# A change to a kernel

A Trainium2 kernel in raw Bass. Each change is traced through the code before it is run; then its result is given, and at the end why.

## The inputs

The reference program's inputs, by name, type and shape:

~~~text
dense_ctx: float32 [512, 16]
ids: int32 [512, 40]
tbl_0: float32 [1000, 64]
tbl_1: float32 [1000, 64]
tbl_2: float32 [1250, 64]
tbl_3: float32 [1000, 64]
tbl_4: float32 [1000, 64]
tbl_5: float32 [125000, 64]
tbl_6: float32 [12500, 64]
tbl_7: float32 [1000, 64]
tbl_8: float32 [12500, 64]
tbl_9: float32 [125000, 64]
tbl_10: float32 [125000, 64]
tbl_11: float32 [12500, 64]
tbl_12: float32 [1000, 64]
tbl_13: float32 [1000, 64]
tbl_14: float32 [1250, 64]
tbl_15: float32 [1250, 64]
tbl_16: float32 [12500, 64]
tbl_17: float32 [1000, 64]
tbl_18: float32 [12500, 64]
tbl_19: float32 [12500, 64]
tbl_20: float32 [1250, 64]
tbl_21: float32 [1000, 64]
tbl_22: float32 [1000, 64]
tbl_23: float32 [1000, 64]
tbl_24: float32 [12500, 64]
tbl_25: float32 [1250, 64]
tbl_26: float32 [1000, 64]
tbl_27: float32 [1250, 64]
tbl_28: float32 [1000, 64]
tbl_29: float32 [1000, 64]
tbl_30: float32 [1000, 64]
tbl_31: float32 [1000, 64]
tbl_32: float32 [1000, 64]
tbl_33: float32 [1000, 64]
tbl_34: float32 [1250, 64]
tbl_35: float32 [1250, 64]
tbl_36: float32 [1000, 64]
tbl_37: float32 [1000, 64]
tbl_38: float32 [12500, 64]
tbl_39: float32 [1000, 64]
W_top1: float32 [796, 512]
b_top1: float32 [512]
W_top2: float32 [512, 256]
b_top2: float32 [256]
W_top3: float32 [256, 1]
L0_rec_W: float32 [780, 64, 64]
~~~

## The kernel

This version passes the check below.

~~~python
from contextlib import ExitStack
import numpy as np
import concourse.bass as bass
from concourse import mybir
ALU = mybir.AluOpType
ACT = mybir.ActivationFunctionType
F32 = mybir.dt.float32
I32 = mybir.dt.int32
P = 128
B = 512
BT = B // P
F = 40
D = 64
NP = F // 2
N_DENSE = 16
N1, N2 = 512, 256
M1, M2 = N1 // P, N2 // P
ONE_HOT_PAIRS = (0, 2, 4, 6)
ONE_HOT_FIELDS = (0, 1, 3, 4, 7, 12, 13, 17)
TABLE_ROWS = 1000
TK = 8
KEPT = ((1, 3, 5, 7), (8, 9, 10, 11))
KEPT_PAIRS = KEPT[0] + KEPT[1]
ROWS_FROM = (8, 16)
ROW_PROD_SLOTS = (4, 2)
ROW_W_SLOTS = 2
ROW_SUMS = 16
ROW_EVERY = 2.0
CHUNK = 8
W_SLOTS = 4
Y_SLOTS = 3
G_UNITS = 8
ROW_SLOTS = 4
ROUND = 4
ROW_LAG = 2
BANK_ROUNDS = 8
SUM_LAG = 3
MIX_SLOTS = 2
LEAD = 5
EARLY_JOBS = {0: [("look", 0), ("look", 2), ("turn", 1)], 3: [("look", 4), ("turn", 3)], 11: [("turn", 5)],
              16: [("look", 6)]}
EARLY_PAIRS = 7
TK_STEP = 2
TK_STEPS = TK // TK_STEP
ROWS_AT = {0: [(n, i) for n in range(2) for i in range(TK_STEPS)] + [(2, 0), (2, 1)], 1: [(2, 2)], 2: [(2, 3)],
           4: [(3, 0)], 7: [(3, 1)], 10: [(3, 2)], 13: [(3, 3)]}
PARTIAL_PAIRS = 2
PARTIAL_EVERY = 4
SPACER = 128
PACED_FROM = 12
def plan_order():
    one_hot, others = list(ONE_HOT_FIELDS), [f for f in range(F) if f not in ONE_HOT_FIELDS]
    return [(one_hot if p // 2 in ONE_HOT_PAIRS else others).pop(0) for p in range(F)]
ORDER = plan_order()
GATHERED = [k for k in range(NP) if k not in ONE_HOT_PAIRS]
def plan_units():
    units = []
    for k in range(1, NP):
        own = [("cross", m, k) for m in range(k) if not any(k >= ROWS_FROM[q] and m in KEPT[q] for q in range(2))]
        if k % 4 == 3:
            own.insert(min(k, 6), ("inner", k // 4))
        units += own
    start = units.index(("cross", 0, ROWS_FROM[0]))
    behind = [[] for _ in units]
    for i in range(BT * (NP - ROWS_FROM[0])):
        k, bt = ROWS_FROM[0] + i // BT, i % BT
        behind[max(start + int(ROW_EVERY * i), units.index(("cross", 0, k)) + 2 * bt)].append(("rows", k, bt, 0))
    for k in range(ROWS_FROM[1], NP):
        for bt in range(BT):
            behind[units.index(("cross", 0, k)) + 2 * bt + 1].append(("rows", k, bt, 1))
    units = [u for unit, more in zip(units, behind) for u in [unit] + more]
    return units, {k: units.index(("cross", 0, k)) for k in range(1, NP)}
UNITS, FIRST = plan_units()
STEPS = len(UNITS)
SUMMED = [s for s, u in enumerate(UNITS) if u[0] != "rows"]
ROWED, ROWED_POOL = ([s for s, u in enumerate(UNITS) if u[0] == "rows" and u[3] == q] for q in range(2))
NUMBER = {s: n for units in (SUMMED, ROWED, ROWED_POOL) for n, s in enumerate(units)}
CHUNKS = -(-len(SUMMED) // CHUNK)
ROUNDS = -(-len(SUMMED) // ROUND)
EARLY_BANKS = 2 * PARTIAL_PAIRS
ROW_BANKS = (EARLY_BANKS - 1, EARLY_BANKS + 1)
BANKS = EARLY_BANKS + 3
ROW_GROUPS = NP - ROWS_FROM[0]
GROUPS_IN_BANK = P // ROW_SUMS
LAST_UNITS = len(SUMMED) - ROUND * (ROUNDS - 1)
DENSE_ROW = 16
Z_TURN_AT = ROWED[BT * GROUPS_IN_BANK - 1] + 8
assert STEPS == 195 and ROUNDS == EARLY_BANKS * BANK_ROUNDS + 1 and LAST_UNITS == ROUND - 1
assert ROW_SUMS * (NP - ROWS_FROM[0] + NP - ROWS_FROM[1]) == 2 * P
INNER_AT = {u[1]: s for s, u in enumerate(UNITS) if u[0] == "inner"}
def pairs_of(s):
    unit = UNITS[s]
    if unit[0] == "cross":
        _, m, k = unit
        return [(h, h, hh, 2 * m + h, 2 * k + hh) for h in range(2) for hh in range(2)]
    a = 4 * unit[1]
    return [(n % 2, n // 2, n % 2 ^ n // 2, 2 * (a + n) + n % 2, 2 * (a + n) + 1 - n % 2) for n in range(4)]
def w_columns(s, bank, half):
    at = bank if UNITS[s][0] == "inner" else half
    return slice(D * at, D * at + D)
def bank_of_round(r):
    return (0, 1, 2, EARLY_BANKS, BANKS - 1)[r // BANK_ROUNDS]
def z_row(s, bank, half):
    r, u = divmod(NUMBER[s], ROUND)
    return bank_of_round(r), 32 * u + 4 * (r % BANK_ROUNDS) + 2 * bank + half
def row_pairs(k, q):
    return [(h, 2 * n + hh, 2 * k + h, 2 * m + hh) for h in range(2) for n, m in enumerate(KEPT[q]) for hh in range(2)]
def row_sum(k, q, h, n):
    return ROW_SUMS * (k - ROWS_FROM[q] + ROW_GROUPS * q) + ROW_SUMS // 2 * h + n
ROW_UNITS = [(k, q) for q in range(2) for k in range(ROWS_FROM[q], NP)]
def plan_jobs():
    jobs_at = [[] for _ in range(STEPS)]
    for at, jobs in EARLY_JOBS.items():
        jobs_at[at] += jobs
    for k in range(EARLY_PAIRS, NP):
        jobs_at[FIRST[k] - LEAD].append(("turn", k))
    for q, s in INNER_AT.items():
        jobs_at[max(FIRST[4 * q + 3], s - 6)].append(("mix", q))
    for pair in range(PARTIAL_PAIRS):
        at = SUMMED[ROUND * BANK_ROUNDS * (2 + pair) - 1] + SUM_LAG + 3
        if pair == 1:
            at = max(at, Z_TURN_AT + 4)
        for m in range(M1):
            while any(job[0] == "turn" for jobs in jobs_at[at - PARTIAL_EVERY + 1:at + PARTIAL_EVERY] for job in jobs):
                at += 1
            jobs_at[at].append(("partial", pair, m))
            at += PARTIAL_EVERY
    jobs_at[Z_TURN_AT].append(("z_turn", 0))
    jobs_at[STEPS - 2].append(("z_turn", 1))
    return jobs_at
JOBS_AT = plan_jobs()
JOBS = [job for at in JOBS_AT for job in at]
TURNS = [job for job in JOBS if job[0] != "mix"]
TURN_SEQ = {job: n for n, job in enumerate(TURNS)}
EARLY_TURNS = sum(job[0] != "mix" for job in JOBS_AT[0])
TURN_BANK = [2 * Y_SLOTS - n if n < EARLY_TURNS else 2 * Y_SLOTS for n in range(len(TURNS))]
ON_DVE = [job[0] == "partial" and job[1] > 0 for job in TURNS]
LOOKS = [job[1] for job in TURNS if job[0] == "look"]
def plan_row_groups():
    at = []
    for k, q in ROW_UNITS:
        j, units = k - ROWS_FROM[q], (ROWED, ROWED_POOL)[q]
        free = units[BT * (j - ROW_W_SLOTS + 1) - 1] if j >= ROW_W_SLOTS else FIRST[EARLY_PAIRS - 1 if q == 0 else ROWS_FROM[1] - 2]
        at.append(max(c for c in range(CHUNKS) if c < W_SLOTS or SUMMED[CHUNK * (c - W_SLOTS + 1) - 1] <= free))
    return at
ROW_GROUP_AT = plan_row_groups()
assert LOOKS == list(ONE_HOT_PAIRS)
def round_at(s):
    last = s - SUM_LAG
    if last >= 0 and UNITS[last][0] != "rows" and NUMBER[last] % ROUND == ROUND - 1:
        return NUMBER[last] // ROUND
    return None
def last_of_round(r):
    return SUMMED[min(ROUND * r + ROUND, len(SUMMED)) - 1]
def dlrm_tower(nc, ids, ids_one_hot, row_numbers, small_tables, tables, dense_t, w_units, w_rows, w1, b1, w2, b2, w3, out):
    ctx = ExitStack()
    with ctx:
        def sb(name, shape, dt=F32):
            return ctx.enter_context(nc.sbuf_tensor(name, shape, dt))
        def ps(name, shape):
            return ctx.enter_context(nc.psum_tensor(name, shape, F32))
        def sem(name):
            return ctx.enter_context(nc.semaphore(name))
        ids_sb = sb("ids_sb", [P, BT, F], I32)
        ident = sb("ident", [P, P])
        selector = sb("selector", [P, 62])
        rows = sb("rows", [P, ROW_SLOTS, BT, 2 * D])
        kept = sb("kept", [P, 2, BT, 4, 2 * D])
        x = sb("x", [P, NP, B])
        numbers = sb("numbers", [P, TK])
        w_sb = sb("w_sb", [P, W_SLOTS, CHUNK * P])
        prod = sb("prod", [P, 2 * G_UNITS, B])
        z_sb = sb("z_sb", [P, BANKS, B])
        w3_sb = sb("w3_sb", [P, M2])
        b1_sb = sb("b1_sb", [P, M1])
        b2_sb = sb("b2_sb", [P, M2])
        x_mix = sb("x_mix", [P, MIX_SLOTS, 2, B])
        spacer = sb("spacer", [P, SPACER])
        with nc.sbuf_tensor("one_hot", [P, 2, TK, B], F32) as one_hot, \
                nc.sbuf_tensor("table", [P, len(LOOKS), 2, TK, D], F32) as table:
            pass
        row_prod = [sb("row_prod", [P, ROW_PROD_SLOTS[0], 2, B]), sb("row_prod_pool", [P, ROW_PROD_SLOTS[1], 2, B])]
        w_rows_sb = sb("w_rows_sb", [P, 2, ROW_W_SLOTS, B])
        z_rows = sb("z_rows", [P, BT, 2 * P])
        w1_sb = sb("w1_sb", [P, BANKS, N1])
        w2_sb = sb("w2_sb", [P, M1, N2])
        partial_sb = sb("partial_sb", [P, M1 - 1, B])
        partial = [partial_sb[:, m, :] for m in range(M1 - 1)] + [z_sb[:, 0, :]]
        ids_all = x[:, NP - 2 * len(LOOKS):NP, :].bitcast(I32)
        h1_sb = prod[:, 0:M1, :]
        h2_sb = prod[:, M1:M1 + M2, :]
        y_sb = prod[0:1, M1 + M2, :]
        y_ps = ps("y_ps", [P, Y_SLOTS, 2, B])
        z_ps = ps("z_ps", [P, B])
        t_ps = ps("t_ps", [P, B])[:]
        def turn_ps(n):
            bank = TURN_BANK[n]
            return t_ps if bank == 2 * Y_SLOTS else y_ps[:, bank // 2, bank % 2, :]
        h1_ps = [y_ps[:, m // 2, m % 2, :] for m in range(M1)]
        h2_ps = [y_ps[:, 2, m, :] for m in range(M2)]
        out_ps = t_ps[0:1, :]
        ids_loaded = sem("ids_loaded")
        gathered = [sem(f"gathered{s}") for s in range(len(KEPT_PAIRS) + ROW_SLOTS)]
        w_rows_loaded = [[sem(f"w_rows_loaded{q}_{s}") for s in range(ROW_W_SLOTS)] for q in range(2)]
        w_loaded = [sem(f"w_loaded{s}") for s in range(W_SLOTS)]
        table_loaded = [sem(f"table_loaded{n}") for n in range(len(LOOKS))]
        looked_loaded = [sem(f"looked_loaded{n}") for n in range(len(LOOKS))]
        numbers_loaded = sem("numbers_loaded")
        w1_loaded = sem("w1_loaded")
        mlp_loaded = sem("mlp_loaded")
        dense_loaded = sem("dense_loaded")
        ident_zeroed = sem("ident_zeroed")
        ident_ready = sem("ident_ready")
        spaced = sem("spaced")
        selector_zeroed = sem("selector_zeroed")
        selector_ready = sem("selector_ready")
        z_zeroed = sem("z_zeroed")
        one_hot_made = sem("one_hot_made")
        one_hot_used = sem("one_hot_used")
        turned = sem("turned")
        turn_on_act = sem("turn_on_act")
        turn_on_dve = sem("turn_on_dve")
        mixed = sem("mixed")
        y_ready = sem("y_ready")
        prod_ready = sem("prod_ready")
        round_summed = sem("round_summed")
        rows_summed = sem("rows_summed")
        rows_halved = sem("rows_halved")
        rows_by_pool = sem("rows_by_pool")
        z_saved = sem("z_saved")
        h1_summed = sem("h1_summed")
        h1_added = sem("h1_added")
        h1_ready = sem("h1_ready")
        h2_summed = sem("h2_summed")
        h2_ready = sem("h2_ready")
        out_summed = sem("out_summed")
        out_ready = sem("out_ready")
        out_stored = sem("out_stored")
        def rows_of(n):
            kept_pairs = len(KEPT_PAIRS)
            if n < kept_pairs:
                return n, 1
            return kept_pairs + (n - kept_pairs) % ROW_SLOTS, (n - kept_pairs) // ROW_SLOTS + 1
        def rows_ap(n, bt):
            place, _ = rows_of(n)
            if n < len(KEPT_PAIRS):
                return kept[:, place // 4, bt, place % 4, :]
            return rows[:, place - len(KEPT_PAIRS), bt, :]
        def wait_turn_done(eng, n):
            if ON_DVE[n]:
                eng.wait_ge(turn_on_dve, sum(ON_DVE[:n + 1]))
            else:
                eng.wait_ge(turn_on_act, n + 1 - sum(ON_DVE[:n + 1]))
        def wait_x(eng, k):
            wait_turn_done(eng, TURN_SEQ["look" if k in ONE_HOT_PAIRS else "turn", k])
        block = ctx.enter_context(nc.Block())
        @block.sync
        def _(sp):
            def load_weights(c):
                if c >= W_SLOTS:
                    sp.wait_ge(y_ready, SUMMED[CHUNK * (c - W_SLOTS + 1) - 1] + 1)
                sp.dma_start(w_sb[:, c % W_SLOTS, :], w_units[c]).then_inc(w_loaded[c % W_SLOTS], 16)
            def load_row_weights(n):
                k, q = ROW_UNITS[n]
                j, units = k - ROWS_FROM[q], (ROWED, ROWED_POOL)[q]
                if j >= ROW_W_SLOTS:
                    sp.wait_ge(y_ready, units[BT * (j - ROW_W_SLOTS + 1) - 1] + 1)
                else:
                    sp.wait_ge(turned, TURN_SEQ["look", LOOKS[-1]] + 1)
                sp.dma_start(w_rows_sb[:, q, j % ROW_W_SLOTS, :],
                             w_rows[n]).then_inc(w_rows_loaded[q][j % ROW_W_SLOTS], 16)
            def load_ids(n):
                for h in range(2):
                    sp.dma_start(ids_all[:, 2 * n + h, :], ids_one_hot[2 * n + h:2 * n + h + 1, :].to_broadcast([P, B])
                                 ).then_inc(looked_loaded[n], 16)
            def load_tables(n):
                for h in range(2):
                    sp.dma_start(table[:, n, h, :, :], small_tables[2 * n + h]).then_inc(table_loaded[n], 16)
            sp.dma_start(numbers[:], row_numbers).then_inc(numbers_loaded, 16)
            load_ids(0)
            sp.dma_start(ids_sb[:], ids.rearrange("(t p) f -> p t f", p=P)).then_inc(ids_loaded, 16)
            load_tables(0)
            load_ids(1)
            load_tables(1)
            load_weights(0)
            for n in range(2, len(LOOKS)):
                load_ids(n)
                load_tables(n)
            for c in range(1, CHUNKS):
                load_weights(c)
                for n in range(len(ROW_UNITS)):
                    if ROW_GROUP_AT[n] == c:
                        load_row_weights(n)
                if c == 5:
                    sp.wait_ge(z_zeroed, 1)
                    sp.dma_start(z_sb[DENSE_ROW:DENSE_ROW + N_DENSE, BANKS - 1, :],
                                 dense_t).then_inc(dense_loaded, 16)
                if c == 9:
                    sp.dma_start(w1_sb[:], w1).then_inc(w1_loaded, 16)
                if c == 11:
                    sp.dma_start(w2_sb[:], w2).then_inc(mlp_loaded, 16)
                    sp.dma_start(w3_sb[:], w3).then_inc(mlp_loaded, 16)
                    sp.dma_start(b1_sb[:], b1).then_inc(mlp_loaded, 16)
                    sp.dma_start(b2_sb[:], b2).then_inc(mlp_loaded, 16)
            sp.wait_ge(out_ready, 1)
            sp.dma_start(out.rearrange("b o -> o b"), y_sb).then_inc(out_stored, 16)
            sp.wait_ge(out_stored, 16)
        @block.gpsimd
        def _(pool):
            pool.memset(ident[:], 0.0).then_inc(ident_zeroed, 1)
            pool.wait_ge(ident_zeroed, 1)
            pool.affine_select(out=ident[:], in_=ident[:], compare_op=ALU.not_equal, fill=1.0, base=0,
                               pattern=[[-1, P]], channel_multiplier=1).then_inc(ident_ready, 1)
            def sum_rows(s):
                _, k, bt, q = UNITS[s]
                n, first = NUMBER[s], row_sum(k, q, 0, 0)
                prods = row_prod[1][:, n % ROW_PROD_SLOTS[1]].rearrange("p h (n e) -> p (h n) e", e=D)
                pool.wait_ge(prod_ready, s + 1)
                for level in range(5):
                    half = D >> level + 1
                    pool.tensor_tensor(prods[:, :, 0:half], prods[:, :, 0:half], prods[:, :, half:2 * half],
                                       ALU.add).then_inc(rows_halved, 1)
                    pool.wait_ge(rows_halved, 5 * n + level + 1)
                pool.tensor_tensor(z_rows[:, bt, first:first + ROW_SUMS], prods[:, :, 0], prods[:, :, 1],
                                   ALU.add).then_inc(rows_by_pool, 1)
            pool.wait_ge(ids_loaded, 16)
            summed = 0
            for n, k in enumerate(GATHERED):
                place, use = rows_of(n)
                if use > 1:
                    pool.wait_ge(turned, TURN_SEQ["turn", GATHERED[n - ROW_SLOTS]] + 1)
                for i in range(2 * BT):
                    h, bt = divmod(i, BT)
                    f = ORDER[2 * k + h]
                    if (at := 2 * BT * n + i) > 0:
                        pool.memset(spacer[:], 0.0).then_inc(spaced, 1)
                        pool.wait_ge(spaced, at)
                    if k >= PACED_FROM:
                        pace = FIRST[k - 2] + i * (FIRST[k - 1] - FIRST[k - 2]) // (2 * BT)
                        while summed < len(ROWED_POOL) and ROWED_POOL[summed] + 3 <= pace:
                            sum_rows(ROWED_POOL[summed])
                            summed += 1
                        pool.wait_ge(y_ready, pace)
                    pool.indirect_dma_start(
                        rows_ap(n, bt)[:, h * D:(h + 1) * D], None, tables[f],
                        bass.IndirectOffsetOnAxis(ap=ids_sb[:, bt, f:f + 1], axis=0),
                    ).then_inc(gathered[place], 16)
            for s in ROWED_POOL[summed:]:
                sum_rows(s)
        @block.scalar
        def _(act):
            def copy_turn(job):
                n = TURN_SEQ[job]
                if job[0] == "partial" and job[1]:
                    return
                act.wait_ge(turned, n + 1)
                if job[0] in ("look", "turn"):
                    act.activation(x[:, job[1], :], turn_ps(n), ACT.Copy).then_inc(turn_on_act, 1)
                elif job[0] == "z_turn":
                    act.activation(z_sb[:, ROW_BANKS[job[1]], :], turn_ps(n), ACT.Copy).then_inc(turn_on_act, 1)
                else:
                    act.activation(partial[job[2]], turn_ps(n), ACT.Copy).then_inc(turn_on_act, 1)
            def mix(q):
                if q >= MIX_SLOTS:
                    act.wait_ge(prod_ready, INNER_AT[q - MIX_SLOTS] + 1)
                for n in range(4):
                    k, into, other = 4 * q + n, D * (n % 2 ^ n // 2), D * (1 - n % 2)
                    wait_x(act, k)
                    act.activation(x_mix[into:into + D, q % MIX_SLOTS, n // 2, :], x[other:other + D, k, :],
                                   ACT.Copy).then_inc(mixed, 1)
            def save_bank(r):
                act.wait_ge(round_summed, r + 1)
                act.activation(z_sb[:, bank_of_round(r), :], z_ps[:], ACT.Copy).then_inc(z_saved, 1)
            def sum_rows(s):
                _, k, bt, q = UNITS[s]
                act.wait_ge(prod_ready, s + 1)
                for h in range(2):
                    for n in range(ROW_SUMS // 2):
                        own = row_prod[0][:, NUMBER[s] % ROW_PROD_SLOTS[0], h, D * n:D * n + D]
                        column = row_sum(k, q, h, n)
                        ins = act.activation(own, own, ACT.Copy, accum_out=z_rows[:, bt, column:column + 1])
                ins.then_inc(rows_summed, 1)
            for s in range(STEPS):
                for job in JOBS_AT[s]:
                    if job[0] == "mix":
                        mix(job[1])
                    else:
                        copy_turn(job)
                if (r := round_at(s)) is not None and r % BANK_ROUNDS == BANK_ROUNDS - 1:
                    save_bank(r)
                if s - ROW_LAG in ROWED:
                    sum_rows(s - ROW_LAG)
            save_bank(ROUNDS - 1)
            act.wait_ge(mlp_loaded, 64)
            for m in range(M1):
                act.wait_ge(h1_added, m + 1)
                act.activation(h1_sb[:, m, :], partial[m], ACT.Relu, bias=b1_sb[:, m:m + 1]).then_inc(h1_ready, 1)
            for m in range(M2):
                act.wait_ge(h2_summed, m + 1)
                act.activation(h2_sb[:, m, :], h2_ps[m], ACT.Relu, bias=b2_sb[:, m:m + 1]).then_inc(h2_ready, 1)
            act.wait_ge(out_summed, 1)
            act.activation(y_sb, out_ps, ACT.Copy).then_inc(out_ready, 1)
        @block.vector
        def _(dve):
            dve.memset(selector[:], 0.0).then_inc(selector_zeroed, 1)
            dve.memset(z_sb[:, BANKS - 1, :], 0.0).then_inc(z_zeroed, 1)
            dve.wait_ge(selector_zeroed, 1)
            for n in range(2):
                dve.memset(selector[D * n:D * n + D, 30 + n:31 + n], 1.0).then_inc(selector_ready, 1)
            def make_rows(n, step):
                if n == 0 and step == 0:
                    dve.wait_ge(numbers_loaded, 16)
                if step == 0:
                    dve.wait_ge(looked_loaded[n], 32)
                if n > 0 and step < TK_STEPS - 1:
                    dve.wait_ge(one_hot_used, (TK_STEPS - 1) * (n - 1) + step + 1)
                elif n > 0:
                    dve.wait_ge(turned, TURN_SEQ["look", LOOKS[n - 1]] + 1)
                for k in range(TK_STEP * step, TK_STEP * step + TK_STEP):
                    for h in range(2):
                        ins = dve.tensor_scalar(one_hot[:, h, k, :], ids_all[:, 2 * n + h, :],
                                                numbers[:, k:k + 1], None, ALU.is_equal)
                ins.then_inc(one_hot_made, 1)
            def add_partial(job):
                n = TURN_SEQ[job]
                dve.wait_ge(turned, n + 1)
                dve.tensor_tensor(partial[job[2]], turn_ps(n), partial[job[2]], ALU.add).then_inc(turn_on_dve, 1)
            def multiply(s):
                unit, n = UNITS[s], NUMBER[s]
                if unit[0] == "rows":
                    q = unit[3]
                    if n >= ROW_PROD_SLOTS[q]:
                        dve.wait_ge((rows_summed, rows_by_pool)[q], n - ROW_PROD_SLOTS[q] + 1)
                    if n == 0:
                        for place in range(4 * q, 4 * q + 4):
                            dve.wait_ge(gathered[place], 16 * 2 * BT)
                    leaf = kept[:, q, unit[2]:unit[2] + 1, :, :].rearrange("p o n d -> p o (n d)")
                    dve.wait_ge(y_ready, s + 1)
                    dve.tensor_tensor(row_prod[q][:, n % ROW_PROD_SLOTS[q]], y_ps[:, s % Y_SLOTS],
                                      leaf.to_broadcast([P, 2, B]), ALU.mult).then_inc(prod_ready, 1)
                    return
                if n >= G_UNITS:
                    dve.wait_ge(round_summed, (n - G_UNITS) // ROUND + 1)
                if unit[0] == "cross":
                    if unit[1] == 0:
                        wait_x(dve, unit[2])
                    leaf = x[:, unit[2]:unit[2] + 1, :].to_broadcast([P, 2, B])
                else:
                    dve.wait_ge(mixed, 4 * unit[1] + 4)
                    leaf = x_mix[:, unit[1] % MIX_SLOTS, :, :]
                at = 2 * (n % G_UNITS)
                dve.wait_ge(y_ready, s + 1)
                dve.tensor_tensor(prod[:, at:at + 2, :], y_ps[:, s % Y_SLOTS], leaf, ALU.mult).then_inc(prod_ready, 1)
            for s in range(STEPS):
                for n, step in ROWS_AT.get(s, ()):
                    make_rows(n, step)
                for job in JOBS_AT[s]:
                    if job[0] == "partial" and job[1]:
                        add_partial(job)
                multiply(s)
            for m in range(M1):
                dve.wait_ge(h1_summed, m + 1)
                dve.tensor_tensor(partial[m], h1_ps[m], partial[m], ALU.add).then_inc(h1_added, 1)
        @block.tensor
        def _(pe):
            def look_up(pair, dst):
                n = LOOKS.index(pair)
                pe.wait_ge(table_loaded[n], 32)
                for k in range(TK):
                    if k % TK_STEP == 0:
                        pe.wait_ge(one_hot_made, TK_STEPS * n + k // TK_STEP + 1)
                    for h in range(2):
                        ins = pe.matmul(dst[D * h:D * h + D, :], table[:, n, h, k, :], one_hot[:, h, k, :],
                                        start=(k == 0), stop=(k == TK - 1))
                    if k == TK - 1:
                        ins.then_inc(turned, 1)
                    elif k % TK_STEP == TK_STEP - 1:
                        ins.then_inc(one_hot_used, 1)
            def turn(job):
                n = TURN_SEQ[job]
                dst = turn_ps(n)
                if TURN_BANK[n] in TURN_BANK[:n]:
                    wait_turn_done(pe, max(i for i in range(n) if TURN_BANK[i] == TURN_BANK[n]))
                if job[0] == "look":
                    look_up(job[1], dst)
                elif job[0] == "turn":
                    at = GATHERED.index(job[1])
                    place, use = rows_of(at)
                    pe.wait_ge(gathered[place], 16 * 2 * BT * use)
                    for bt in range(BT):
                        ins = pe.transpose(dst[:, P * bt:P * bt + P], rows_ap(at, bt), ident[:])
                    ins.then_inc(turned, 1)
                elif job[0] == "z_turn":
                    own = slice(P * job[1], P * job[1] + P)
                    pe.wait_ge(rows_summed, BT * (ROW_GROUPS if job[1] else GROUPS_IN_BANK))
                    if job[1]:
                        pe.wait_ge(rows_by_pool, len(ROWED_POOL))
                    for bt in range(BT):
                        ins = pe.transpose(dst[:, P * bt:P * bt + P], z_rows[:, bt, own], ident[:])
                    ins.then_inc(turned, 1)
                else:
                    _, pair, m = job
                    if m == 0:
                        if pair == 0:
                            pe.wait_ge(w1_loaded, 16)
                        pe.wait_ge(z_saved, 2 + pair)
                        if pair == 1:
                            wait_turn_done(pe, TURN_SEQ["z_turn", 0])
                    for b in (2 * pair, 2 * pair + 1):
                        ins = pe.matmul(dst, w1_sb[:, b, P * m:P * m + P], z_sb[:, b, :],
                                        start=(b % 2 == 0), stop=(b % 2 == 1))
                    ins.then_inc(turned, 1)
            def multiply(s):
                unit, c = UNITS[s], NUMBER[s] // CHUNK
                if unit[0] == "rows":
                    if unit[2] == 0:
                        j, q = unit[1] - ROWS_FROM[unit[3]], unit[3]
                        pe.wait_ge(w_rows_loaded[q][j % ROW_W_SLOTS], 16 * (j // ROW_W_SLOTS + 1))
                elif NUMBER[s] % CHUNK == 0:
                    pe.wait_ge(w_loaded[c % W_SLOTS], 16 * (c // W_SLOTS + 1))
                if s >= Y_SLOTS:
                    pe.wait_ge(prod_ready, s - Y_SLOTS + 1)
                elif any(bank // 2 == s for bank in TURN_BANK[:EARLY_TURNS]):
                    wait_turn_done(pe, max(n for n in range(EARLY_TURNS) if TURN_BANK[n] // 2 == s))
                at, slot = P * (NUMBER[s] % CHUNK), s % Y_SLOTS
                low, high = slice(0, D), slice(D, P)
                if unit[0] == "rows":
                    _, k, bt, q = unit
                    for h, own in enumerate((low, high)):
                        ins = pe.matmul(y_ps[:, slot, h, :], x[own, k, P * bt:P * bt + P],
                                        w_rows_sb[own, q, (k - ROWS_FROM[q]) % ROW_W_SLOTS, :], start=True, stop=True)
                    ins.then_inc(y_ready, 1)
                    return
                if unit[0] == "cross":
                    _, m, k = unit
                    if m == 0:
                        wait_x(pe, k)
                    if k == 1:
                        wait_x(pe, 0)
                    for h, own in enumerate((low, high)):
                        ins = pe.matmul(y_ps[:, slot, h, :], w_sb[own, c % W_SLOTS, at:at + P], x[own, m, :],
                                        start=True, stop=True)
                    ins.then_inc(y_ready, 1)
                    return
                for bank in range(2):
                    for h, own in enumerate((low, high)):
                        ins = pe.matmul(y_ps[(low, high)[h ^ bank], slot, bank, :],
                                        w_sb[own, c % W_SLOTS, at + D * bank:at + D * bank + D],
                                        x[own, 4 * unit[1] + 2 * bank + h, :], start=True, stop=True)
                ins.then_inc(y_ready, 1)
            def sum_round(r):
                units = range(ROUND * r, min(ROUND * r + ROUND, len(SUMMED)))
                pe.wait_ge(prod_ready, last_of_round(r) + 1)
                if r == 0:
                    pe.wait_ge(selector_ready, 2)
                elif r % BANK_ROUNDS == 0:
                    pe.wait_ge(z_saved, r // BANK_ROUNDS)
                row = 4 * (r % BANK_ROUNDS)
                for n in range(2):
                    for u in units:
                        last = n == 1 and (r % BANK_ROUNDS == BANK_ROUNDS - 1 or u + ROUND >= len(SUMMED))
                        q = 32 * (u % ROUND)
                        ins = pe.matmul(z_ps[q:q + 32, :], selector[:, 30 - row - 2 * n:62 - row - 2 * n],
                                        prod[:, 2 * (u % G_UNITS) + n, :],
                                        start=(n == 0 and row == 0), stop=last)
                if r == ROUNDS - 1:
                    pe.wait_ge(dense_loaded, 16)
                    ins = pe.matmul(z_ps[32 * LAST_UNITS:32 * LAST_UNITS + 32, :], ident[:, 0:32], z_sb[:, BANKS - 1, :],
                                    start=True, stop=True)
                ins.then_inc(round_summed, 1)
            def first_layer(b, m):
                if m == 0 and b == ROW_BANKS[1]:
                    wait_turn_done(pe, TURN_SEQ["z_turn", 1])
                elif m == 0:
                    pe.wait_ge(z_saved, 4 if b == EARLY_BANKS else 5)
                return pe.matmul(h1_ps[m], w1_sb[:, b, P * m:P * m + P], z_sb[:, b, :],
                                 start=(b == EARLY_BANKS), stop=(b == BANKS - 1))
            pe.wait_ge(ident_ready, 1)
            for s in range(STEPS):
                for job in JOBS_AT[s]:
                    if job[0] != "mix":
                        turn(job)
                multiply(s)
                if (r := round_at(s)) is not None:
                    sum_round(r)
            for r in range(ROUNDS - 1):
                if last_of_round(r) + SUM_LAG >= STEPS:
                    sum_round(r)
            assert STEPS % Y_SLOTS == 0
            pe.wait_ge(prod_ready, STEPS - 2)
            for m in range(2):
                first_layer(EARLY_BANKS, m)
            sum_round(ROUNDS - 1)
            pe.wait_ge(prod_ready, STEPS)
            for b in range(EARLY_BANKS, BANKS):
                for m in range(2 if b == EARLY_BANKS else 0, M1):
                    ins = first_layer(b, m)
                    if b == BANKS - 1:
                        ins.then_inc(h1_summed, 1)
            pe.wait_ge(mlp_loaded, 64)
            for k in range(M1):
                pe.wait_ge(h1_ready, k + 1)
                for m in range(M2):
                    ins = pe.matmul(h2_ps[m], w2_sb[:, k, P * m:P * m + P], h1_sb[:, k, :],
                                    start=(k == 0), stop=(k == M1 - 1))
                    if k == M1 - 1:
                        ins.then_inc(h2_summed, 1)
            for k in range(M2):
                pe.wait_ge(h2_ready, k + 1)
                ins = pe.matmul(out_ps, w3_sb[:, k:k + 1], h2_sb[:, k, :], start=(k == 0), stop=(k == M2 - 1))
            ins.then_inc(out_summed, 1)
def pair_numbers():
    return {p: n for n, p in enumerate(zip(*np.triu_indices(F, k=1)))}
def lay_out_units(w):
    number = pair_numbers()
    laid = np.zeros((CHUNKS, P, CHUNK, P), w.dtype)
    for s in SUMMED:
        c, at = divmod(NUMBER[s], CHUNK)
        for rows, bank, half, i, j in pairs_of(s):
            i, j = ORDER[i], ORDER[j]
            m = w[number[(i, j)]] if i < j else w[number[(j, i)]].T
            laid[c, D * rows:D * rows + D, at, w_columns(s, bank, half)] = m
    return laid.reshape(CHUNKS, P, CHUNK * P)
def lay_out_rows(w):
    number = pair_numbers()
    laid = np.zeros((len(ROW_UNITS), P, B), w.dtype)
    for at, (k, q) in enumerate(ROW_UNITS):
        for h, n, i, j in row_pairs(k, q):
            i, j = ORDER[i], ORDER[j]
            laid[at, D * h:D * h + D, D * n:D * n + D] = w[number[(i, j)]] if i < j else w[number[(j, i)]].T
    return laid
def lay_out_top1(w):
    number = pair_numbers()
    laid = np.zeros((P, BANKS, N1), w.dtype)
    for s in SUMMED:
        for _, bank, half, i, j in pairs_of(s):
            z_bank, row = z_row(s, bank, half)
            i, j = ORDER[i], ORDER[j]
            laid[row, z_bank] = w[number[(min(i, j), max(i, j))]]
    for k, q in ROW_UNITS:
        for h, n, i, j in row_pairs(k, q):
            z_bank, row = divmod(row_sum(k, q, h, n), P)
            i, j = ORDER[i], ORDER[j]
            laid[row, ROW_BANKS[z_bank]] = w[number[(min(i, j), max(i, j))]]
    dense_row = 32 * LAST_UNITS + DENSE_ROW
    laid[dense_row:dense_row + N_DENSE, BANKS - 1] = w[len(number):]
    return laid
def lay_out_table(t):
    laid = np.zeros((P * TK, D), t.dtype)
    laid[:TABLE_ROWS] = t
    return laid.reshape(P, TK, D)
def kernel(**inputs):
    import concourse.bacc as _bacc
    from concourse.bass_utils import run_bass_kernel_spmd as _run
    a = {name: np.ascontiguousarray(x) for name, x in inputs.items()}
    gathered = [f for f in range(F) if f not in ONE_HOT_FIELDS]
    arrays = {
        "in_ids": a["ids"],
        "in_ids_one_hot": np.ascontiguousarray(a["ids"][:, ONE_HOT_FIELDS].T),
        "in_row_numbers": np.arange(P * TK, dtype=np.float32).reshape(P, TK),
        "in_small_tables": np.stack([lay_out_table(a[f"tbl_{f}"]) for f in ONE_HOT_FIELDS]),
        **{f"in_tbl_{f}": a[f"tbl_{f}"] for f in gathered},
        "in_dense_t": np.ascontiguousarray(a["dense_ctx"].T),
        "in_w_units": lay_out_units(a["L0_rec_W"]),
        "in_w_rows": lay_out_rows(a["L0_rec_W"]),
        "in_w1": lay_out_top1(a["W_top1"]),
        "in_b1": np.ascontiguousarray(a["b_top1"].reshape(M1, P).T),
        "in_w2": np.ascontiguousarray(a["W_top2"].reshape(M1, P, N2).transpose(1, 0, 2)),
        "in_b2": np.ascontiguousarray(a["b_top2"].reshape(M2, P).T),
        "in_w3": np.ascontiguousarray(a["W_top3"].reshape(M2, P).T),
    }
    nc = _bacc.Bacc("TRN2", target_bir_lowering=False, num_devices=1)
    ap = {name: nc.dram_tensor(name, x.shape, mybir.dt.from_np(x.dtype), kind="ExternalInput").ap()
          for name, x in arrays.items()}
    out = nc.dram_tensor("out_y", (B, 1), F32, kind="ExternalOutput").ap()
    dlrm_tower(nc, ap["in_ids"], ap["in_ids_one_hot"], ap["in_row_numbers"], ap["in_small_tables"],
               {f: ap[f"in_tbl_{f}"] for f in gathered}, ap["in_dense_t"], ap["in_w_units"], ap["in_w_rows"],
               ap["in_w1"], ap["in_b1"], ap["in_w2"], ap["in_b2"], ap["in_w3"], out)
    r = _run(nc, [arrays], core_ids=[0])
    return r.results[0]["out_y"]
~~~

## The check

Each version is built for the chip and then run in the instruction-level simulator with its race detector on. The run must end, and the outputs must be finite and agree with the reference within bounds. A version can fail by a data race, a semaphore race, a deadlock, NaN or inf, wrong values, a read of memory that it has not written, or a refusal by the build. The simulator fills memory that was never written with NaN and refuses most reads of bytes that still belong to an earlier tile.

## Change 1, to the kernel above

~~~diff
--- before.py
+++ after.py
@@ -21,11 +21,11 @@
 TK = 8
 KEPT = ((1, 3, 5, 7), (8, 9, 10, 11))
 KEPT_PAIRS = KEPT[0] + KEPT[1]
-ROWS_FROM = (8, 16)
+ROWS_FROM = (9, 16)
 ROW_PROD_SLOTS = (4, 2)
 ROW_W_SLOTS = 2
 ROW_SUMS = 16
-ROW_EVERY = 2.0
+ROW_EVERY = (2.5, 1.8)
 CHUNK = 8
 W_SLOTS = 4
 Y_SLOTS = 3
@@ -61,10 +61,14 @@
             own.insert(min(k, 6), ("inner", k // 4))
         units += own
     start = units.index(("cross", 0, ROWS_FROM[0]))
+    before_pool = units.index(("cross", 0, ROWS_FROM[1])) - start
     behind = [[] for _ in units]
     for i in range(BT * (NP - ROWS_FROM[0])):
         k, bt = ROWS_FROM[0] + i // BT, i % BT
-        behind[max(start + int(ROW_EVERY * i), units.index(("cross", 0, k)) + 2 * bt)].append(("rows", k, bt, 0))
+        at = ROW_EVERY[0] * i
+        if at > before_pool:
+            at = before_pool + ROW_EVERY[1] * (i - before_pool / ROW_EVERY[0])
+        behind[max(start + int(at), units.index(("cross", 0, k)) + 2 * bt)].append(("rows", k, bt, 0))
     for k in range(ROWS_FROM[1], NP):
         for bt in range(BT):
             behind[units.index(("cross", 0, k)) + 2 * bt + 1].append(("rows", k, bt, 1))
@@ -85,8 +89,9 @@
 LAST_UNITS = len(SUMMED) - ROUND * (ROUNDS - 1)
 DENSE_ROW = 16
 Z_TURN_AT = ROWED[BT * GROUPS_IN_BANK - 1] + 8
-assert STEPS == 195 and ROUNDS == EARLY_BANKS * BANK_ROUNDS + 1 and LAST_UNITS == ROUND - 1
-assert ROW_SUMS * (NP - ROWS_FROM[0] + NP - ROWS_FROM[1]) == 2 * P
+assert STEPS == 195 and ROUNDS == EARLY_BANKS * BANK_ROUNDS + 2 and LAST_UNITS == ROUND - 1
+ROW_COLUMNS = ROW_SUMS * (NP - ROWS_FROM[0] + NP - ROWS_FROM[1])
+assert P < ROW_COLUMNS <= 2 * P
 INNER_AT = {u[1]: s for s, u in enumerate(UNITS) if u[0] == "inner"}
 def pairs_of(s):
     unit = UNITS[s]
@@ -181,7 +186,7 @@
             pass
         row_prod = [sb("row_prod", [P, ROW_PROD_SLOTS[0], 2, B]), sb("row_prod_pool", [P, ROW_PROD_SLOTS[1], 2, B])]
         w_rows_sb = sb("w_rows_sb", [P, 2, ROW_W_SLOTS, B])
-        z_rows = sb("z_rows", [P, BT, 2 * P])
+        z_rows = sb("z_rows", [P, BT, ROW_COLUMNS])
         w1_sb = sb("w1_sb", [P, BANKS, N1])
         w2_sb = sb("w2_sb", [P, M1, N2])
         partial_sb = sb("partial_sb", [P, M1 - 1, B])
@@ -357,7 +362,8 @@
                 if job[0] in ("look", "turn"):
                     act.activation(x[:, job[1], :], turn_ps(n), ACT.Copy).then_inc(turn_on_act, 1)
                 elif job[0] == "z_turn":
-                    act.activation(z_sb[:, ROW_BANKS[job[1]], :], turn_ps(n), ACT.Copy).then_inc(turn_on_act, 1)
+                    own = slice(0, ROW_COLUMNS - P if job[1] else P)
+                    act.activation(z_sb[own, ROW_BANKS[job[1]], :], turn_ps(n)[own, :], ACT.Copy).then_inc(turn_on_act, 1)
                 else:
                     act.activation(partial[job[2]], turn_ps(n), ACT.Copy).then_inc(turn_on_act, 1)
             def mix(q):
@@ -491,12 +497,12 @@
                         ins = pe.transpose(dst[:, P * bt:P * bt + P], rows_ap(at, bt), ident[:])
                     ins.then_inc(turned, 1)
                 elif job[0] == "z_turn":
-                    own = slice(P * job[1], P * job[1] + P)
+                    own = slice(P * job[1], min(P * job[1] + P, ROW_COLUMNS))
                     pe.wait_ge(rows_summed, BT * (ROW_GROUPS if job[1] else GROUPS_IN_BANK))
                     if job[1]:
                         pe.wait_ge(rows_by_pool, len(ROWED_POOL))
                     for bt in range(BT):
-                        ins = pe.transpose(dst[:, P * bt:P * bt + P], z_rows[:, bt, own], ident[:])
+                        ins = pe.transpose(dst[0:own.stop - own.start, P * bt:P * bt + P], z_rows[:, bt, own], ident[:])
                     ins.then_inc(turned, 1)
                 else:
                     _, pair, m = job
@@ -566,14 +572,15 @@
                 if r == ROUNDS - 1:
                     pe.wait_ge(dense_loaded, 16)
                     ins = pe.matmul(z_ps[32 * LAST_UNITS:32 * LAST_UNITS + 32, :], ident[:, 0:32], z_sb[:, BANKS - 1, :],
-                                    start=True, stop=True)
+                                    start=False, stop=True)
                 ins.then_inc(round_summed, 1)
             def first_layer(b, m):
                 if m == 0 and b == ROW_BANKS[1]:
                     wait_turn_done(pe, TURN_SEQ["z_turn", 1])
                 elif m == 0:
                     pe.wait_ge(z_saved, 4 if b == EARLY_BANKS else 5)
-                return pe.matmul(h1_ps[m], w1_sb[:, b, P * m:P * m + P], z_sb[:, b, :],
+                own = slice(0, ROW_COLUMNS - P if b == ROW_BANKS[1] else P)
+                return pe.matmul(h1_ps[m], w1_sb[own, b, P * m:P * m + P], z_sb[own, b, :],
                                  start=(b == EARLY_BANKS), stop=(b == BANKS - 1))
             pe.wait_ge(ident_ready, 1)
             for s in range(STEPS):
~~~

### Trace

1. Hunks in order.
 - `ROWS_FROM = (9, 16)` and `ROW_EVERY = (2.5, 1.8)`: shift pair 8's kept products from row units back to cross units; alter `UNITS`, `FIRST`, `ROWED`, and every plan made from them.
 - `plan_units`: places the q=0 row units with a two-slope rule.
 - Asserts: `ROUNDS` is now 34; `ROW_COLUMNS` is new.
 - `z_rows`: narrower, `[P, BT, ROW_COLUMNS]`.
 - ACT `z_turn` copy: partitions limited by `own`.
 - PE `z_turn`: fewer columns transposed.
 - Dense matmul into `z_ps`: `start=False`.
 - `first_layer`: contraction limited for `ROW_BANKS[1]`.

2. Counts. Cross units: k=1..8 give 36; k=9..15 give 5+6+...+11 = 56; k=16..19 give 8+9+10+11 = 38; total 130. Inner units: 5. So `len(SUMMED)` = 135. Row units: 11·4 = 44 for q=0 and 4·4 = 16 for q=1. `STEPS` = 195. `ROUNDS` = ceil(135/4) = 34 = 4·8+2, and `LAST_UNITS` = 135−132 = 3. `ROW_COLUMNS` = 16·15 = 240. `STEPS % Y_SLOTS` is 0. All asserts hold.

3. Two-slope placement. `start` = 36 + 2 inner = 38. `("cross", 0, 16)` is at 38+56+2 = 96, so `before_pool` = 58.
 - i=0..3: int of 0, 2.5, 5, 7.5 gives places 38, 40, 43, 45.
 - i=31: 58+1.8·(31−23.2) = 72.04, place 110.
 - i=43 (k=19, bt=3): 58+1.8·19.8 = 93.64, place 38+93 = 131. `("cross", 0, 19)` is at 135−12 = 123, and 123+6 = 129 is smaller, so 131 stands.
 The largest index is below 135, so `behind` is not overrun. Places rise with i, so `NUMBER` follows i. Each row unit comes after its pair's `("cross", 0, k)`, where PE runs `wait_x(pe, k)`.

4. Dense matmul. Do rounds 32 and 33 share `z_ps` properly? Round 32 has row=0, units 128..131, quadrants 0..3, `start=True` on n=0. Round 33 has row=4, units 132..134, quadrants 0..2, no start. Quadrant 3 therefore holds unit 131's sums at rows 96..99. The dense matmul writes partitions 96..127; with `start=True` it would replace those sums, with `start=False` it adds. The written-bits of quadrant 3 were set by round 32 over all 512 columns. Operand `z_sb[:, BANKS - 1, :]` is zero outside rows 16..31, so rows 96..99 get plus zero and rows 112..127 get the dense features, matching `dense_row` = 112. Unit 131 carried `stop=True` (131+4 ≥ 135) before this add; the Trainium skill's PSUM page says the last-matmul flag has no observable effect. Values hold.

5. Narrow z_turn. Columns 128..239 transpose to `dst[0:112]`; the stationary side is 128 by 112 and `ident` is 128 by 128, so shapes agree. ACT copies 112 partitions, and `first_layer` contracts over the same 112 at `b == ROW_BANKS[1]` = 5. Partitions 112..127 of that bank, never written, are never read. `row_sum` tops out at 16·(3+11)+15 = 239, inside `z_rows`. Legal and covered.

6. First z_turn timing. Row i=31 sits behind unit 110, with 31 earlier q=0 rows and 7 earlier q=1 rows (97, 99, 101, 103, 105, 107, 109): step 111+31+7 = 149. `Z_TURN_AT` = 157. ACT runs `sum_rows(149)` at s=151, before its z_turn copy at 157. PE's wait for `rows_summed` 32 is met.

7. Second z_turn timing: is ACT's last `sum_rows` also ahead of its copy? The job is planned by `jobs_at[STEPS - 2].append(("z_turn", 1))`, that is s=193. The last q=0 row lies behind unit 131. After it come units 132, 133, 134 only, because the last q=1 row is at place 123+6+1 = 130. So the order at the end is: 131 at step 190, `("rows", 19, 3, 0)` at 191, then 192, 193, 194.
 ACT sums step 191 when `s - ROW_LAG in ROWED`, so at s = 193. Its loop body runs `for job in JOBS_AT[s]` first, then `save_bank`, then `sum_rows(s - ROW_LAG)`.

8. Following that at s=193 on ACT. `copy_turn(("z_turn", 1))` begins with `act.wait_ge(turned, n + 1)`. That increment comes from PE's `turn(job)`, which first runs `pe.wait_ge(rows_summed, BT * (ROW_GROUPS if job[1] else GROUPS_IN_BANK))` = 4·11 = 44. `rows_summed` gets one increment per `sum_rows`, on ACT only. By then ACT has issued those for i=0..42, so 43. The 44th is behind ACT's own wait on the same queue. PE waits for 44, ACT waits for PE.

9. Can anything else break the ring? `turned` is incremented only by PE turns, and PE is in order with no later turn reachable. `rows_by_pool` feeds a different wait. ACT is strict FIFO by the Trainium skill's TensorE page, so `sum_rows(191)` cannot pass the wait. DVE then stops at `multiply(193)`, which needs `y_ready` 194. For comparison, the earlier plan put the last q=0 row behind unit max(30+94, 119+6) = 125 of 131, with one q=1 row after it: step 188, summed at s=190, three trips ahead of the copy. The slope change moved it to 191 and used up that margin.

10. Remaining places before step 193. `plan_row_groups` derives its chunks from the new `ROWED`, and `load_row_weights` still waits on `y_ready` of the slot's last user. DVE's `round_summed` wait for n=134 is (126)//4+1 = 32, met by round 31. FIRST[19] is step 174, so pair 19's turn is at 169; pair-1 partials start at 161 and step around it, ending before 193. No race appears on the way.

11. Weighing. Layout, accumulation and partial-bank accesses hold. The circular wait between ACT's z_turn copy and PE's need for the 44th row sum arises on every schedule, at step 193, before any output is stored. The forecast is a hang.

Verdict before the run: it deadlocks (chance of passing: 3 in 100).

### Result

The version deadlocked.

~~~text
DeadlockException: Deadlock detected!
simulate(): machine quiescent with 31 timeline(s) still parked — deadlock:
  core 0 I-132: parked on SemWait { wait: SyncWait { sync_type: semaphore, id: 145, ant_name: Some("y_ready"), wait_mode: sem_ge_imm, wait_value: Some(164), wait_reg: None }, receive_overhead_ns: 0 }
  core 0 I-1715: parked on SemWait { wait: SyncWait { sync_type: semaphore, id: 146, ant_name: Some("prod_ready"), wait_mode: sem_ge_imm, wait_value: Some(160), wait_reg: None }, receive_overhead_ns: 8 }
  core 0 I-2493: parked on SemWait { wait: SyncWait { sync_type: semaphore, id: 145, ant_name: Some("y_ready"), wait_mode: sem_ge_imm, wait_value: Some(158), wait_reg: None }, receive_overhead_ns: 7 }
[cut]
~~~

## Trying a fix

The cut message shows three waits. `prod_ready` 160 fits ACT's `sum_rows(159)`; `y_ready` 158 is DVE's `multiply(157)`; `y_ready` 164 is SP's load for (19, 0), since `ROWED[35]` is 163. Step 157 is `("rows", 18, 0, 1)`, so PE, whose line is cut, likely waits for `w_rows_loaded[1][0]`. `ROW_GROUP_AT` puts (18, 0), (19, 0), (18, 1), (19, 1) in chunk 16, loaded in that order: the load PE needs is queued behind a wait for step 163. The new `ROW_EVERY` and `ROWS_FROM` set this off. Loads within a chunk must go by first use; each wait then precedes its need. Steps 7 and 8 found a second circle, at 193: `sum_rows(191)` must precede the copy, so `z_turn` 1 moves one step.

~~~diff
--- before.py
+++ after.py
@@ -132,5 +132,5 @@
             at += PARTIAL_EVERY
     jobs_at[Z_TURN_AT].append(("z_turn", 0))
-    jobs_at[STEPS - 2].append(("z_turn", 1))
+    jobs_at[STEPS - 1].append(("z_turn", 1))
     return jobs_at
 JOBS_AT = plan_jobs()
@@ -294,5 +294,6 @@
             for c in range(1, CHUNKS):
                 load_weights(c)
-                for n in range(len(ROW_UNITS)):
+                for n in sorted(range(len(ROW_UNITS)),
+                                key=lambda n: UNITS.index(("rows", ROW_UNITS[n][0], 0, ROW_UNITS[n][1]))):
                     if ROW_GROUP_AT[n] == c:
                         load_row_weights(n)
~~~

Chunk 16 now loads (18, 1), (18, 0), (19, 1), (19, 0), with waits 136, 150, 153, 164 and first uses at steps 157, 167, 177, 180, so no load blocks an earlier need. ACT sums step 191 at trip 193 and copies at 194. Slot order per q is kept and no buffer grows. The remaining risk is in code the hang hid: the dense matmul adding to quadrant 3 after a stop, and the narrow transpose. Chance of passing: 88 in 100.

The patched version stopped with an error in the simulator.

~~~text
RuntimeError: I-3807: start=False matmul into z_ps outside an open accumulation group in that PSUM bank (none started, already stopped, or the data belongs to another group): missing start=True?
~~~

### A second try, on top of the first

The first try's faults are gone: no deadlock is reported, and another fault that the hang hid now shows. I-3807 is most likely the dense matmul, which change 1 turned to `start=False`. With 135 units in `SUMMED`, round 32 holds units 128..131 and round 33 units 132..134. In `sum_round`, `u + ROUND >= len(SUMMED)` is 135 >= 135 for unit 131, so its n=1 matmul closes quadrant 3 in round 32. Round 33 leaves that quadrant alone, and the dense matmul then adds at partitions 96..127 to a closed group. Step 4 saw this stop but took it as harmless. The dense matmul must keep adding, since rows 96..99 hold unit 131's sums. The early stop has to go: in the last bank only round 33 and the dense matmul may stop.

~~~diff
--- before.py
+++ after.py
@@ -566,5 +566,5 @@
                 for n in range(2):
                     for u in units:
-                        last = n == 1 and (r % BANK_ROUNDS == BANK_ROUNDS - 1 or u + ROUND >= len(SUMMED))
+                        last = n == 1 and (r % BANK_ROUNDS == BANK_ROUNDS - 1 or r == ROUNDS - 1)
                         q = 32 * (u % ROUND)
                         ins = pe.matmul(z_ps[q:q + 32, :], selector[:, 30 - row - 2 * n:62 - row - 2 * n],
~~~

Quadrant 3 now stays open from round 32 until the dense matmul, which covers the same 32 partitions and 512 columns and carries `stop=True`. Quadrants 0..2 still stop at units 132, 133 and 134. ACT reads `z_ps` only after `round_summed` 34, behind every stop. Earlier banks end at a round with remainder 7 as before. What remains unseen is the first layer's 112-row contraction and the final comparison; the row layout agrees on both sides. Chance of passing: 91 in 100.

The patched version passed the check.

The pass confirms the two guesses at left-out text: PE's wait and the instruction behind I-3807. The load order cures the hang; the moved `z_turn` was not run alone. Going by first use is one order that works here, not the only one: (18, 0), (18, 1), (19, 1), (19, 0) would also do by the code, since the wait for 150 is met before step 157. The stop edit changes flags only: on a chip, where the stop flag has no observable effect, the sums would be the same without it (not run), so this edit meets the simulator's rule and cures no fault of the chip. The patched version was not run on a chip. It gives up one step of lead for the last transpose. Nothing asserts that step 191 stays the last q=0 row: at 192, `STEPS - 1` would hang too.

## Why change 1 failed

The rule is from the code: SP issues in order, so a load must not queue behind a wait that only the step of its first use, or a later one, can meet. Before the change, pair 18's q=1 load went out in chunk 15, ahead of pair 19's q=0 load. A chip would hang on the same waits (not run).

The simulator's rule: a `start=False` matmul, called as in this kernel, needs an open group. The old dense matmul opened its own.

The trace in hindsight. Right outcome, wrong cause: steps 7 to 9 found a second cycle, at step 193, that the run never reached. It is real by the code; the patched version moves that z_turn to `STEPS - 1`, after ACT's `sum_rows(191)`. Its own failure is not run.

Step 10 is where the cause was missed: it closes `load_row_weights` because it "still waits on `y_ready` of the slot's last user", without comparing that wait with the loads queued behind it.

Step 11 is false in "arises on every schedule, at step 193": PE stops at 157.

Step 4 named unit 131's `stop=True` and passed it on what the Trainium skill's PSUM page says of hardware. The sums would hold there, but the simulator refuses this add to a stopped group, so step 11's "accumulation" did not hold for this check.

To carry over. When a change moves units that free and use weight slots, list one queue's loads in issue order, with each load's wait step and first-use step, and check that the step each wait needs comes before the first use of every load behind it. When a matmul turns to `start=False`, also find the last `stop=True` on its region.
